# A change to a kernel

A Trainium2 kernel in Tile for eight cores. Each change is traced through the code before it is run; then its result is given, and at the end why.

## The inputs

From the reference program:

~~~python
kernel_name = 'mk_seq_preln_d2_jaxref_r8_a04901'
~~~

The reference program's inputs, by name, type and shape, before any split over the cores:

~~~text
L0_attn_x: bfloat16 [4, 512, 256]
L0_attn_W_q: bfloat16 [256, 256]
L0_attn_W_k: bfloat16 [256, 256]
L0_attn_W_v: bfloat16 [256, 256]
L0_attn_W_o: bfloat16 [256, 256]
L0_ffn_Wr: bfloat16 [256, 12]
L0_ffn_br: bfloat16 [12]
L0_ffn_w1: bfloat16 [12, 256, 640]
L0_ffn_b1: bfloat16 [12, 640]
L0_ffn_w2: bfloat16 [12, 640, 256]
L0_ffn_b2: bfloat16 [12, 256]
L0_ffn_Wp1: bfloat16 [256, 128]
L0_ffn_bp1: bfloat16 [128]
L0_ffn_Wp2: bfloat16 [128, 1]
L0_ffn_bp2: bfloat16 [1]
L1_attn_kv_k: bfloat16 [32, 128, 256]
L1_attn_kv_v: bfloat16 [32, 128, 256]
L1_attn_Wq: bfloat16 [256, 256]
L1_attn_Wo: bfloat16 [256, 256]
L1_ffn_gate_w: bfloat16 [8, 256]
L1_ffn_w_gate: bfloat16 [8, 256, 176]
L1_ffn_w_up: bfloat16 [8, 256, 176]
L1_ffn_w_down: bfloat16 [8, 176, 256]
L1_ffn_shgate_w: bfloat16 [256]
L1_ffn_shw_gate: bfloat16 [256, 352]
L1_ffn_shw_up: bfloat16 [256, 352]
L1_ffn_shw_down: bfloat16 [352, 256]
~~~

## The kernel

This version passes the check below.

~~~python
import numpy as np
import concourse.bass as bass
import concourse.tile as tile
from concourse import mybir
from concourse.masks import make_identity
from contextlib import ExitStack
BF = mybir.dt.bfloat16
HF = mybir.dt.float16
F32 = mybir.dt.float32
I32 = mybir.dt.int32
ACT = mybir.ActivationFunctionType
OP = mybir.AluOpType
AX = mybir.AxisListType
GROUP = [list(range(8))]
NH = 1760
NT = 14
def input_shard_spec():
    return {"L0_attn_x": ("core_a", None, None)}
def kernel(tc, ins, outs):
    nc = tc.nc
    PE, V, A, G = nc.tensor, nc.vector, nc.scalar, nc.gpsimd
    ins = {k: v[tuple(slice(None) for _ in v.shape)] for k, v in ins.items()}
    x = ins["L0_attn_x"]
    out = outs[0][:, :, :]
    with ExitStack() as es:
        pf = es.enter_context(tc.psum_pool(name="pf", bufs=1))
        F = lambda s, d, n: pf.tile(s, d, name=n, tag="f", bufs=1)
        const = es.enter_context(tc.sbuf_pool(name="const", bufs=1))
        wp = es.enter_context(tc.sbuf_pool(name="wp", bufs=1))
        act = es.enter_context(tc.sbuf_pool(name="act", bufs=1))
        es2 = es.enter_context(ExitStack())
        early = es2.enter_context(tc.sbuf_pool(name="early", bufs=1))
        sp = es2.enter_context(tc.sbuf_pool(name="a0", bufs=1))
        kvp = es2.enter_context(tc.sbuf_pool(name="kvp", bufs=1))
        A.preload_act_table_set("natural_log_exp_and_others")
        quarter = nc.sync.snap(nc.sync.partition_id() % 4)
        xb = early.tile([128, 4, 2, 256], BF, name="xb")
        xo = x.rearrange("g (c p) d -> c p g d", p=128)
        for j in range(4):
            idx = quarter if j == 0 else nc.sync.snap((quarter + j) % 4)
            nc.sync.dma_start(out=xb[:, j, :, :], in_=xo[bass.ds(idx, 1)].rearrange("o p g d -> p (o g) d"))
        def load(name, shape, src, eng=nc.sync, dtype=BF, pool=None):
            t = (pool or wp).tile(shape, dtype, name=name)
            eng.dma_start(out=t[:], in_=src)
            return t
        kt2 = lambda a: a.rearrange("(k p) e -> p k e", p=128)
        wq = load("wq", [128, 2, 256], kt2(ins["L0_attn_W_q"]), nc.scalar, pool=early)
        wk = load("wk", [128, 2, 256], kt2(ins["L0_attn_W_k"]), nc.scalar, pool=early)
        wv = load("wv", [128, 2, 256], kt2(ins["L0_attn_W_v"]), nc.scalar, pool=early)
        wo = load("wo", [128, 2, 256], kt2(ins["L0_attn_W_o"]), nc.scalar, pool=early)
        kf = ins["L1_attn_kv_k"].rearrange("n b d -> (n b) d").rearrange("(p t) d -> p t d", t=32)
        vf = ins["L1_attn_kv_v"].rearrange("n b d -> (n b) d").rearrange("(p t) d -> p t d", t=32)
        kraw, vraw, w1, w2, bulk = [None] * 8, [None] * 8, [None] * 12, [None] * 12, []
        SYNC = mybir.DependencyInfo(mybir.DependencyClass.Sync, mybir.DependencyReason.DATA)
        def big(out_, in_):
            d = nc.sync.dma_start(out=out_, in_=in_)
            if len(bulk) >= 3:
                tc.add_manual_dep(d.ins, bulk[-3].ins.name, SYNC)
            if held:
                tc.add_manual_dep(d.ins, held.pop().ins.name, SYNC)
            bulk.append(d)
        held = []
        def hold(inst):
            held[:] = [inst]
        def load_kv(dst, src, c):
            t = kvp.tile([128, 4, 256], BF, name="kv", tag="kv", bufs=8)
            big(t[:], src[:, c * 4:(c + 1) * 4, :])
            dst[c] = t
        def load_w(e):
            w1[e] = wp.tile([128, 2, 640], BF, name=f"w1_{e}")
            big(w1[e][:], kt2(ins["L0_ffn_w1"][e]))
            w2[e] = wp.tile([128, 5, 256], BF, name=f"w2_{e}")
            big(w2[e][:], ins["L0_ffn_w2"][e].rearrange("(t p) h -> p t h", p=128))
        wr = load("wr", [128, 2, 12], kt2(ins["L0_ffn_Wr"]), nc.scalar)
        br = load("br", [1, 12], ins["L0_ffn_br"].rearrange("(o e) -> o e", o=1), nc.scalar)
        b1 = load("b1", [60, 128], ins["L0_ffn_b1"].rearrange("e (t p) -> (e t) p", p=128), nc.scalar)
        for c in range(4):
            load_kv(kraw, kf, c)
        for e in range(5):
            load_w(e)
        for e in range(5, 10):
            load_w(e)
        b2 = load("b2", [12, 256], ins["L0_ffn_b2"])
        wp1 = load("wp1", [128, 2, 128], kt2(ins["L0_ffn_Wp1"]))
        bp1 = load("bp1", [1, 128], ins["L0_ffn_bp1"].rearrange("(o p) -> o p", o=1))
        wp2 = load("wp2", [1, 128], ins["L0_ffn_Wp2"].rearrange("p o -> o p"))
        bp2 = load("bp2", [1, 1], ins["L0_ffn_bp2"].rearrange("(p o) -> p o", o=1))
        wq1 = load("wq1", [128, 2, 256], kt2(ins["L1_attn_Wq"]), pool=early)
        wo1 = load("wo1", [128, 2, 256], kt2(ins["L1_attn_Wo"]), pool=early)
        gw = load("gw", [8, 256], ins["L1_ffn_gate_w"], pool=early)
        shg = load("shg", [1, 256], ins["L1_ffn_shgate_w"].rearrange("(o d) -> o d", o=1), pool=early)
        idf = const.tile([128, 128], F32, name="idf")
        make_identity(nc, idf[:])
        idb = const.tile([128, 128], BF, name="idb")
        G.tensor_copy(idb[:], idf[:])
        idh = const.tile([128, 128], HF, name="idh")
        idi = G.tensor_copy(idh[:], idf[:])
        onesf = const.tile([128, 128], F32, name="onesf")
        V.memset(onesf[:], 1.0)
        epst = const.tile([128, 1], F32, name="epst")
        V.memset(epst[:], 1e-5)
        parm = const.tile([128, 2], F32, name="parm")
        V.reduce_sum(parm[:], idf[:].rearrange("p (a b d) -> p b a d", b=2, d=16), axis=AX.XY)
        sel9f = const.tile([9, NT * 128], BF, name="sel9f")
        vp = wp.tile([128, 32, 16, 32], BF, name="vp")
        with tc.issue_after(idi.ins):
            G.memset(sel9f[:], 1.0)
            G.affine_select(out=sel9f[:, 0:1408].rearrange("k (e i) -> k e i", e=8), in_=sel9f[:, 0:1408].rearrange("k (e i) -> k e i", e=8),
                            compare_op=OP.is_equal, fill=0.0, base=0, pattern=[[-1, 8], [0, 176]], channel_multiplier=1)
            G.affine_select(out=sel9f[:, 1408:1792], in_=sel9f[:, 1408:1792],
                            compare_op=OP.is_equal, fill=0.0, base=-8, pattern=[[0, 384]], channel_multiplier=1)
            for c in range(4):
                G.memset(vp[:, c * 8:(c + 1) * 8, :, 16:32], 1.0)
        def rstd(var, n, pool, nm):
            ln = pool.tile([128, n, 1], F32, name=f"ln{nm}")
            A.activation(ln[:], var, ACT.Ln, bias=epst[:])
            rs = pool.tile([128, n, 1], F32, name=f"rs{nm}")
            ex = A.activation(rs[:], ln[:], ACT.Exp, scale=-0.5)
            return rs, ex
        def ln_stats(xs, pool, nm):
            n = len(xs)
            mv = pool.tile([128, n, 2], F32, name=f"mv{nm}")
            for i, xx in enumerate(xs):
                st = pool.tile([128, 6], F32, name=f"st{nm}{i}")
                V.bn_stats(st[:], xx)
                V.bn_aggr(mv[:, i, :], st[:])
            return mv
        def ln_apply(xs, outs_, mv, pool, nm, act_from=99):
            n = len(xs)
            rs, ex = rstd(mv[:, :, 1:2], n, pool, nm)
            if act_from < n:
                nb = pool.tile([128, n, 1], F32, name=f"nb{nm}")
                V.scalar_tensor_tensor(nb[:], mv[:, :, 0:1], -1.0, rs[:], OP.mult, OP.mult)
            for i, xx in enumerate(xs):
                if i < act_from:
                    V.tensor_scalar(outs_[i], xx, mv[:, i, 0:1], rs[:, i, :], OP.subtract, OP.mult)
                else:
                    A.activation(outs_[i], xx, ACT.Identity, bias=nb[:, i, :], scale=rs[:, i, :])
            return ex
        kT1 = act.tile([128, 2, 4096], BF, name="kT1")
        mine8 = act.tile([8, 128], F32, name="mine8")
        wp2b = act.tile([128, 128], F32, name="wp2b")
        thr = act.tile([128, 1], F32, name="thr")
        vbase = nc.vector.snap((nc.vector.partition_id() // 4) * 4)
        x1 = act.tile([128, 2, 256], F32, name="x1")
        x2 = act.tile([128, 2, 256], F32, name="x2")
        acc = act.tile([128, 2, 256], F32, name="acc")
        xTb = act.tile([128, 2, 2, 128], HF, name="xTb")
        mwf = act.tile([128, 2, 12], F32, name="mwf")
        mwT = act.tile([12, 2, 128], HF, name="mwT")
        qe = act.tile([128, 2, 2, 2, 128], HF, name="qe")
        b1T = act.tile([128, 60], F32, name="b1T")
        wqT = act.tile([128, 2, 256], BF, name="wqT")
        woT = act.tile([128, 2, 256], BF, name="woT")
        g9 = act.tile([128, 2, 9], F32, name="g9")
        wp1f = act.tile([128, 2, 128], F32, name="wp1f")
        on = act.tile([128, 2, 256], HF, name="on")
        def moe_up(g, ph):
            hrs = [act.tile([128, 5, 128], HF, name="hr", tag="hr", bufs=12) for _ in range(12)]
            jobs = []
            for q in range(3):
                jobs += [[(e, t) for t in range(4)] for e in range(4 * q, 4 * q + 4)] + [[(e, 4) for e in range(4 * q, 4 * q + 4)]]
            for job in jobs:
                hp = ph([128, 4, 128], F32, "hp")
                for i, (e, t) in enumerate(job):
                    for k in range(2):
                        PE.matmul(hp[:, i, :], w1[e][:, k, t * 128:(t + 1) * 128], xTb[:, g, k, :], start=(k == 0), stop=(k == 1))
                for i, (e, t) in enumerate(job):
                    bb = b1T[:, e * 5 + t:e * 5 + t + 1]
                    if i % 2 == 0:
                        A.activation(hrs[e][:, t, :], hp[:, i, :], ACT.Relu, bias=bb)
                    else:
                        V.tensor_scalar(hrs[e][:, t, :], hp[:, i, :], bb, 0.0, OP.add, OP.max)
            return hrs
        def moe_down(g, hrs, py):
            for e in range(12):
                yp = py([128, 256], F32, "yp")
                for t in range(5):
                    PE.matmul(yp[:], hrs[e][:, t, :], w2[e][:, t, :], start=(t == 0), stop=(t == 4))
                if e == 0:
                    V.tensor_scalar(acc[:, g, :], yp[:], mwf[:, g, e:e + 1], None, OP.mult)
                else:
                    V.scalar_tensor_tensor(acc[:, g, :], yp[:], mwf[:, g, e:e + 1], acc[:, g, :], OP.mult, OP.add)
                if e == 6:
                    bp = py([128, 256], F32, "bp")
                    PE.matmul(bp[:], mwT[:, g, :], b2[:], start=True, stop=True)
                    V.tensor_add(acc[:, g, :], bp[:], acc[:, g, :])
        def moe(g, ph, py):
            def relu(hr, t, src, e):
                bb = b1T[:, e * 5 + t:e * 5 + t + 1]
                V.tensor_scalar(hr[:, t, :], src, bb, 0.0, OP.add, OP.max)
            def up(dst, e, t):
                for k in range(2):
                    PE.matmul(dst, w1[e][:, k, t * 128:(t + 1) * 128], xTb[:, g, k, :], start=(k == 0), stop=(k == 1))
            def scale_add(src, e):
                if e == 0:
                    V.tensor_scalar(acc[:, g, :], src, mwf[:, g, e:e + 1], None, OP.mult)
                else:
                    V.scalar_tensor_tensor(acc[:, g, :], src, mwf[:, g, e:e + 1], acc[:, g, :], OP.mult, OP.add)
            prev = None
            for e in range(13):
                if e < 12:
                    hr = act.tile([128, 5, 128], HF, name="hr", tag="hr", bufs=12)
                    hp = ph([128, 4, 128], F32, "hp")
                    for t in range(4):
                        up(hp[:, t, :], e, t)
                    yield
                    for t in range(4):
                        relu(hr, t, hp[:, t, :], e)
                    yield
                yp = py([128, 512], F32, "yp")
                if e < 12:
                    up(yp[:, 256:384], e, 4)
                if prev is not None:
                    for t in range(5):
                        PE.matmul(yp[:, 0:256], prev[:, t, :], w2[e - 1][:, t, :], start=(t == 0), stop=(t == 4))
                if e == 12:
                    PE.matmul(yp[:, 256:512], mwT[:, g, :], b2[:], start=True, stop=True)
                yield
                if e < 12:
                    relu(hr, 4, yp[:, 256:384], e)
                if prev is not None:
                    scale_add(yp[:, 0:256], e - 1)
                if e == 12:
                    V.tensor_add(acc[:, g, :], yp[:, 256:512], acc[:, g, :])
                prev = hr
                yield
        gate_mm = []
        def gate_q(g, pt_, sp, idle):
            pT = pt_([128, 2], F32, "pT")
            for k in range(2):
                PE.matmul(pT[:, k:k + 1], acc[:, g, k * 128:(k + 1) * 128], onesf[:, 0:1], start=True, stop=True)
            yield
            pTs = sp.tile([128, 2], F32, name=f"pTs{g}")
            V.tensor_scalar(pTs[:], pT[:], 1.0 / 512.0, None, OP.mult)
            yield
            z1 = pt_([1, 128], F32, "z1")
            for k in range(2):
                PE.matmul(z1[:], pTs[:, k:k + 1], wp1f[:, k, :], start=(k == 0), stop=(k == 1))
            yield
            zm = sp.tile([1, 128], F32, name=f"zm{g}")
            V.scalar_tensor_tensor(zm[:], bp1[:], 0.25, z1[:], OP.mult, OP.add)
            yield
            zall = sp.tile([8, 128], F32, name=f"zall{g}")
            with tc.collective(replica_groups=GROUP, shared_outs=[zall[:]], sems=1) as cc:
                (recv,) = cc.sems
                cc.remote_dma_broadcast_einops(zall[:], zm[:], remote_sem=recv, repeat="R p f -> S (R p) f")
                cc.wait_inc(recv, 16, acquire=[zall[:]])
            xs = sp.tile([128, 256], F32, name=f"xs{g}")
            V.tensor_add(xs[:], acc[:, g, :], x1[:, g, :])
            for _ in range(idle):
                yield
            zb = pt_([128, 128], F32, "zb")
            gate_mm.append(PE.matmul(zb[:], mine8[:], zall[:], start=True, stop=True))
            yield
            zs = sp.tile([128, 128], F32, name=f"zs{g}")
            gp = sp.tile([128, 1], F32, name=f"gp{g}")
            V.scalar_tensor_tensor(zs[:], zb[:], 0.0, wp2b[:], OP.max, OP.mult, accum_out=gp[:])
            V.tensor_scalar(gp[:], gp[:], thr[:], -0.8, OP.is_gt, OP.mult)
            V.scalar_tensor_tensor(x2[:, g, :], acc[:, g, :], gp[:], xs[:], OP.mult, OP.add)
            mv = ln_stats([x2[:, g, :]], sp, f"c{g}")
            yield
            yield
            xn2 = sp.tile([128, 256], HF, name=f"xn2{g}")
            ln_apply([x2[:, g, :]], [xn2[:]], mv, sp, f"c{g}")
            yield
            tp = pt_([128, 2, 128], HF, "tpx")
            for k in range(2):
                PE.transpose(tp[:, k, :], xn2[:, k * 128:(k + 1) * 128], idh[:])
            yield
            xT2 = sp.tile([128, 2, 128], HF, name=f"xT2{g}")
            V.tensor_copy(xT2[:], tp[:])
            yield
            qp = pt_([128, 2, 128], F32, "qp")
            for hf in range(2):
                for k in range(2):
                    PE.matmul(qp[:, hf, :], wqT[:, k, hf * 128:(hf + 1) * 128], xT2[:, k, :], start=(k == 0), stop=(k == 1))
            yield
            V.tensor_scalar(qe[:, g, :, 0, :], qp[:], parm[:, 0:1], None, OP.mult)
            if g == 0:
                A.activation(qe[:, g, :, 1, :], qp[:], ACT.Copy, scale=parm[:, 1:2])
            else:
                V.tensor_scalar(qe[:, g, :, 1, :], qp[:], parm[:, 1:2], None, OP.mult)
            yield
        def ffn(g, ph, sp, tail):
            tp = ph([128, 2, 128], HF, "tpo")
            for k in range(2):
                PE.transpose(tp[:, k, :], on[:, g, k * 128:(k + 1) * 128], idh[:])
            yield
            onT = sp.tile([128, 2, 128], HF, name="onT")
            V.tensor_copy(onT[:], tp[:])
            yield
            xp = ph([128, 256], F32, "xp")
            for k in range(2):
                PE.matmul(xp[:], onT[:, k, :], woT[:, k, :], start=(k == 0), stop=(k == 1))
            yield
            x3 = sp.tile([128, 256], F32, name="x3")
            V.tensor_add(x3[:], xp[:], x2[:, g, :])
            mv = ln_stats([x3[:]], sp, "d")
            yield
            yield
            xn3 = sp.tile([128, 256], F32, name="xn3")
            ex = ln_apply([x3[:]], [xn3[:]], mv, sp, "d")
            yield
            tp = ph([128, 2, 128], F32, "tpf")
            for k in range(2):
                PE.transpose(tp[:, k, :], xn3[:, k * 128:(k + 1) * 128], idf[:])
            yield
            xTb3 = sp.tile([128, 2, 128], HF, name="xTb3")
            xTf = sp.tile([128, 2, 128], F32, name="xTf")
            V.tensor_copy(xTf[:], tp[:])
            V.tensor_copy(xTb3[:], tp[:])
            yield
            lp = ph([128, 9], F32, "lp")
            for k in range(2):
                PE.matmul(lp[:], xTf[:, k, :], g9[:, k, :], start=(k == 0), stop=(k == 1))
            yield
            lg = sp.tile([128, 9], F32, name="lg")
            V.tensor_copy(lg[:], lp[:])
            m8 = sp.tile([128, 8], F32, name="m8")
            V.max(m8[:], lg[:, 0:8])
            nm = sp.tile([128, 1], F32, name="nm")
            V.tensor_scalar(nm[:], m8[:, 0:1], -1.0, None, OP.mult)
            cf = sp.tile([128, 8], F32, name="cf")
            V.tensor_scalar(cf[:], lg[:, 0:8], m8[:, 1:2], None, OP.is_ge)
            yield
            yield
            ex = sp.tile([128, 8], F32, name="ex")
            exi = A.activation(ex[:], lg[:, 0:8], ACT.Exp, bias=nm[:])
            if tail:
                with tc.issue_after(exi.ins):
                    A.preload_act_table_set("silu_and_others")
            sg = sp.tile([128, 1], F32, name="sg")
            A.activation(sg[:], lg[:, 8:9], ACT.Tanh, scale=0.5)
            s2 = sp.tile([128, 1], F32, name="s2")
            V.scalar_tensor_tensor(cf[:], ex[:], 1.0, cf[:], OP.mult, OP.mult, accum_out=s2[:])
            V.reciprocal(s2[:], s2[:])
            cmb = sp.tile([128, 9], HF, name="cmb")
            w = 1.0 if tail else 0.5
            V.tensor_scalar(cmb[:, 0:8], cf[:], s2[:], w, OP.mult, OP.mult)
            V.tensor_scalar(cmb[:, 8:9], sg[:], 0.5 * w, 0.5 * w, OP.mult, OP.add)
            yield
            ctp = ph([9, 128], HF, "ctp")
            PE.transpose(ctp[:], cmb[:], idh[:])
            yield
            cT = sp.tile([9, 128], HF, name="cT")
            V.tensor_copy(cT[:], ctp[:])
            yield
            cbs = sp.tile([128, NT, 128], HF, name="cbs")
            for c in range(4):
                n = min(4, NT - c * 4)
                cb = ph([128, n, 128], F32, "cb")
                for i in range(n):
                    PE.matmul(cb[:, i, :], sel9f[:, (c * 4 + i) * 128:(c * 4 + i + 1) * 128], cT[:], start=True, stop=True)
                yield
                V.tensor_copy(cbs[:, c * 4:c * 4 + n, :], cb[:])
                yield
            h3 = sp.tile([128, NT, 128], HF, name="h3")
            step = 2 if tail else 1
            for t0 in range(0, NT, step):
                gu = ph([128, 2, step, 128], F32, "gu")
                rs = [128 if t0 + i < 13 else 96 for i in range(step)]
                for i in range(step):
                    t = t0 + i
                    cs = slice(t * 128, t * 128 + rs[i])
                    for k in range(2):
                        PE.matmul(gu[0:rs[i], 0, i, :], wg[:, k, cs], xTb3[:, k, :], start=(k == 0), stop=(k == 1))
                    for k in range(2):
                        PE.matmul(gu[0:rs[i], 1, i, :], wu[:, k, cs], xTb3[:, k, :], start=(k == 0), stop=(k == 1))
                yield
                parts = [(0, step, rs[0])] if len(set(rs)) == 1 else [(0, 1, 128), (1, 2, 96)]
                for a, b, r in parts:
                    sl = slice(t0 + a, t0 + b)
                    th_ = sp.tile([128, 2, 128], HF, name="th", tag="th", bufs=7)
                    if tail:
                        A.activation(th_[0:r, a:b, :], gu[0:r, 0, a:b, :], ACT.Silu)
                        V.tensor_mul(h3[0:r, sl, :], th_[0:r, a:b, :], gu[0:r, 1, a:b, :])
                    else:
                        A.activation(th_[0:r, a:b, :], gu[0:r, 0, a:b, :], ACT.Tanh, scale=0.5)
                        h1 = sp.tile([128, 2, 128], HF, name="h1", tag="h1", bufs=2)
                        V.scalar_tensor_tensor(h1[0:r, a:b, :], th_[0:r, a:b, :], 1.0, gu[0:r, 0, a:b, :], OP.add, OP.mult)
                        V.tensor_mul(h3[0:r, sl, :], h1[0:r, a:b, :], gu[0:r, 1, a:b, :])
                    V.tensor_mul(h3[0:r, sl, :], h3[0:r, sl, :], cbs[0:r, sl, :])
                yield
            yo = ph([128, 256], F32, "yo")
            for t in range(NT):
                r = 128 if t < 13 else 96
                PE.matmul(yo[:], h3[0:r, t, :], wd[0:r, t, :], start=(t == 0), stop=(t == NT - 1))
                if t in (4, 9):
                    yield
                    yield
            yield
            x4 = sp.tile([128, 256], BF, name="x4")
            V.tensor_add(x4[:], yo[:], x3[:])
            ev = sp.tile([128, 8, 256], BF, name="ev")
            with tc.collective(replica_groups=GROUP, shared_outs=[ev[:]], sems=1) as cc:
                (recv,) = cc.sems
                cc.remote_dma_broadcast_einops(ev[:], x4[:], remote_sem=recv, repeat="R p f -> S p R f")
                cc.wait_inc(recv, 16, acquire=[ev[:]])
            ov = out.rearrange("(a b) (c p) d -> b p a c d", b=2, p=128)
            for a in range(2):
                nc.sync.dma_start(out=ov[g, :, a], in_=ev[:, a * 4:(a + 1) * 4, :])
            yield
        with tc.psum_pool(name="pre", bufs=1) as ps:
            T = lambda shape, dt, name: ps.tile(shape, dt, name=name, tag="t", bufs=2)
            M = lambda shape, dt, name: ps.tile(shape, dt, name=name, tag="m", bufs=3)
            K = lambda shape, dt, name: ps.tile(shape, dt, name=name, tag="k", bufs=2)
            xn = sp.tile([128, 2, 4, 256], HF, name="xn")
            for g in range(2):
                xs_ = [xb[:, j, g, :] for j in range(4)]
                mv = ln_stats(xs_, sp, f"a{g}")
                ln_apply(xs_, [xn[:, g, j, :] for j in range(4)], mv, sp, f"a{g}", act_from=2)
            wT = {}
            for nm, w in (("q", wq), ("k", wk), ("v", wv)):
                tp = T([128, 2, 256], BF, "tpw")
                for k in range(2):
                    for e in range(2):
                        PE.transpose(tp[:, e, k * 128:(k + 1) * 128], w[:, k, e * 128:(e + 1) * 128], idb[:])
                wT[nm] = sp.tile([128, 2, 256], BF, name=f"w{nm}T")
                A.copy(wT[nm][:], tp[:])
            wa = sp.tile([128, 2, 256], HF, name="wa")
            wvo = sp.tile([128, 2, 256], HF, name="wvo")
            for dst, l, r in ((wa, wT["q"], wT["k"]), (wvo, wT["v"], wo)):
                mp = M([128, 2, 256], F32, "mpw")
                for d in range(2):
                    for e in range(2):
                        PE.matmul(mp[:, d, :], l[:, e, d * 128:(d + 1) * 128], r[:, e, :], start=(e == 0), stop=(e == 1))
                A.copy(dst[:], mp[:])
            wrf = sp.tile([128, 2, 12], F32, name="wrf")
            brf = sp.tile([1, 12], F32, name="brf")
            brb = sp.tile([128, 12], F32, name="brb")
            st = sp.tile([128, 2, 24], F32, name="stt")
            def ktrans(c):
                for k in range(2):
                    ktp = K([128, 512], BF, "ktp")
                    for j in range(4):
                        PE.transpose(ktp[:, j * 128:(j + 1) * 128], kraw[c][:, j, k * 128:(k + 1) * 128], idb[:])
                    if k == 0 or c < 4:
                        A.copy(kT1[:, k, c * 512:(c + 1) * 512], ktp[:])
                    else:
                        V.tensor_copy(kT1[:, k, c * 512:(c + 1) * 512], ktp[:])
            def l0(g):
                xnT = sp.tile([128, 2, 512], HF, name=f"xnT{g}")
                tp = T([128, 2, 4, 128], HF, "tpx")
                for k in range(2):
                    for j in range(4):
                        PE.transpose(tp[:, k, j, :], xn[:, g, j, k * 128:(k + 1) * 128], idh[:])
                V.tensor_copy(xnT[:, 0, :], tp[:, 0, :, :].rearrange("p j t -> p (j t)"))
                A.copy(xnT[:, 1, :], tp[:, 1, :, :].rearrange("p j t -> p (j t)"))
                yield
                qp = M([128, 2, 128], F32, "qp0")
                for d in range(2):
                    for k in range(2):
                        PE.matmul(qp[:, d, :], wa[:, k, d * 128:(d + 1) * 128], xnT[:, k, 0:128], start=(k == 0), stop=(k == 1))
                q2 = sp.tile([128, 2, 128], HF, name=f"q2{g}")
                V.tensor_copy(q2[:], qp[:])
                yield
                s = M([128, 512], F32, "s0")
                for k in range(2):
                    PE.matmul(s[:], q2[:, k, :], xnT[:, k, :], start=(k == 0), stop=(k == 1))
                nmx = sp.tile([128, 1], F32, name=f"nmx{g}")
                V.reduce_max(nmx[:], s[:], axis=AX.X)
                V.tensor_scalar(nmx[:], nmx[:], -1.0 / 16.0, None, OP.mult)
                p0 = sp.tile([128, 4, 128], HF, name=f"p0{g}")
                zz = sp.tile([128, 1], F32, name=f"zz{g}")
                A.activation(p0[:].rearrange("p j t -> p (j t)"), s[:], ACT.Exp, bias=nmx[:], scale=1.0 / 16.0, accum_out=zz[:])
                rz = sp.tile([128, 1], F32, name=f"rz{g}")
                V.reciprocal(rz[:], zz[:])
                yield
                tp = T([128, 4, 128], HF, "tpp")
                for j in range(4):
                    PE.transpose(tp[:, j, :], p0[:, j, :], idh[:])
                pT0 = sp.tile([128, 4, 128], HF, name=f"pT0{g}")
                V.tensor_copy(pT0[:], tp[:])
                yield
                ox = M([128, 2, 128], F32, "ox")
                for d in range(2):
                    for j in range(4):
                        PE.matmul(ox[:, d, :], xn[:, g, j, d * 128:(d + 1) * 128], pT0[:, j, :], start=(j == 0), stop=(j == 3))
                oxs = sp.tile([128, 2, 128], HF, name=f"oxs{g}")
                A.copy(oxs[:], ox[:])
                yield
                o0 = M([128, 256], F32, "o0")
                for d in range(2):
                    PE.matmul(o0[:], oxs[:, d, :], wvo[:, d, :], start=(d == 0), stop=(d == 1))
                V.scalar_tensor_tensor(x1[:, g, :], o0[:], rz[:], xb[:, 0, g, :], OP.mult, OP.add)
                yield
                xn1 = sp.tile([128, 256], F32, name=f"xn1{g}")
                mv = ln_stats([x1[:, g, :]], sp, f"b{g}")
                ln_apply([x1[:, g, :]], [xn1[:]], mv, sp, f"b{g}")
                tp = T([128, 2, 128], F32, "tpf")
                for k in range(2):
                    PE.transpose(tp[:, k, :], xn1[:, k * 128:(k + 1) * 128], idf[:])
                xTf = sp.tile([128, 2, 128], F32, name=f"xTf0{g}")
                V.tensor_copy(xTf[:], tp[:])
                A.copy(xTb[:, g, :, :], tp[:])
                yield
                lp = T([128, 12], F32, "lp")
                for k in range(2):
                    PE.matmul(lp[:], xTf[:, k, :], wrf[:, k, :], start=(k == 0), stop=(k == 1))
                lg = sp.tile([128, 12], F32, name=f"lg0{g}")
                V.tensor_add(lg[:], lp[:], brb[:])
                m8 = sp.tile([128, 8], F32, name=f"m80{g}")
                V.max(m8[:], lg[:])
                nm = sp.tile([128, 1], F32, name=f"nm0{g}")
                V.tensor_scalar(nm[:], m8[:, 0:1], -1.0, None, OP.mult)
                ex = sp.tile([128, 12], F32, name=f"ex0{g}")
                z = sp.tile([128, 1], F32, name=f"z0{g}")
                A.activation(ex[:], lg[:], ACT.Exp, bias=nm[:], accum_out=z[:])
                V.tensor_scalar(st[:, g, 12:24], lg[:], m8[:, 2:3], None, OP.is_ge)
                rz2 = sp.tile([128, 1], F32, name=f"rz2{g}")
                V.reciprocal(rz2[:], z[:])
                V.tensor_scalar(ex[:], ex[:], -1.0, None, OP.add)
                sl = sp.tile([128, 12], F32, name=f"sl0{g}")
                A.activation(sl[:], ex[:], ACT.Exp, scale=rz2[:])
                s3 = sp.tile([128, 1], F32, name=f"s3{g}")
                V.scalar_tensor_tensor(st[:, g, 0:12], sl[:], 1.0, st[:, g, 12:24], OP.mult, OP.mult, accum_out=s3[:])
                V.reciprocal(s3[:], s3[:])
                V.tensor_scalar(st[:, g, 0:12], st[:, g, 0:12], s3[:], None, OP.mult)
                yield
            gens = [l0(0), l0(1)]
            step = 0
            live = [0, 1]
            started = [True, False]
            while live:
                for g in list(live):
                    if g == 1 and step < 1:
                        continue
                    try:
                        next(gens[g])
                    except StopIteration:
                        live.remove(g)
                if step == 0:
                    V.tensor_copy(wrf[:], wr[:])
                    V.tensor_copy(brf[:], br[:])
                    bp_ = T([128, 12], F32, "brp")
                    PE.matmul(bp_[:], onesf[0:1, :], brf[:], start=True, stop=True)
                    V.tensor_copy(brb[:], bp_[:])
                if step == 2:
                    btp = T([128, 60], BF, "btp")
                    PE.transpose(btp[:], b1[:], idb[0:60, 0:60])
                    V.tensor_copy(b1T[:], btp[:])
                if step in (2, 4, 6, 7):
                    ktrans((2, 4, 6, 7).index(step))
                step += 1
            sps = T([1, 24], F32, "sps")
            for g in range(2):
                PE.matmul(sps[:], onesf[:, 0:1], st[:, g, :], start=(g == 0), stop=(g == 1))
            mine = sp.tile([1, 24], F32, name="mine")
            every = sp.tile([8, 24], F32, name="every")
            V.tensor_copy(mine[:], sps[:])
            with tc.collective(replica_groups=GROUP, shared_outs=[every[:]], sems=1) as cc:
                (recv,) = cc.sems
                cc.remote_dma_broadcast_einops(every[:], mine[:], remote_sem=recv, repeat="R p f -> S (R p) f")
                cc.wait_inc(recv, 16, acquire=[every[:]])
            wps = T([128, 24], F32, "wps")
            got = PE.matmul(wps[:], onesf[0:8, :], every[:], start=True, stop=True)
            hold(got)
            for e in range(10, 12):
                load_w(e)
            for c in range(4, 8):
                load_kv(kraw, kf, c)
            for c in range(4):
                load_kv(vraw, vf, c)
            hrs = moe_up(0, M)
            web = sp.tile([128, 12], F32, name="web")
            V.tensor_scalar(web[:], wps[:, 12:24], 1.0, None, OP.max)
            V.reciprocal(web[:], web[:])
            V.tensor_mul(web[:], web[:], wps[:, 0:12])
            for g in range(2):
                V.tensor_mul(mwf[:, g, :], st[:, g, 12:24], web[:])
            def vcopy(c):
                G.tensor_copy(vp[:, c * 4:(c + 1) * 4, :, 0:16], vraw[c][:].rearrange("p t (h d) -> p t h d", d=16))
            def prep():
                V.tensor_copy(wp1f[:], wp1[:])
                row = sp.tile([1, 264], F32, name="row")
                V.memset(row[:, 0:8], 0.0)
                V.memset(row[:, bass.ds(vbase, 4)], 1.0)
                V.tensor_copy(row[:, 8:136], wp2[:])
                V.tensor_scalar(row[:, 136:137], bp2[:], -1.0, float(np.log(7.0 / 3.0)), OP.mult, OP.add)
                tp = T([128, 129], F32, "tpg")
                PE.matmul(tp[:], onesf[0:1, :], row[:, 8:137], start=True, stop=True)
                V.tensor_copy(wp2b[:], tp[:, 0:128])
                V.tensor_copy(thr[:], tp[:, 128:129])
                tp = T([8, 128], F32, "tpm")
                PE.matmul(tp[:], row[:, 0:8], onesf[0:1, :], start=True, stop=True)
                V.tensor_copy(mine8[:], tp[:])
                yield
                for c in range(4):
                    vcopy(c)
                for dst, w in ((wqT, wq1), (woT, wo1)):
                    tp = T([128, 2, 256], BF, "tpw1")
                    for jt in range(2):
                        for it in range(2):
                            PE.transpose(tp[:, it, jt * 128:(jt + 1) * 128], w[:, jt, it * 128:(it + 1) * 128], idb[:])
                    V.tensor_copy(dst[:], tp[:])
                    yield
                tp = T([128, 2, 10], BF, "tp9")
                for k in range(2):
                    PE.transpose(tp[:, k, 0:8], gw[:, k * 128:(k + 1) * 128], idb[0:8, 0:8])
                    PE.transpose(tp[:, k, 8:9], shg[:, k * 128:(k + 1) * 128], idb[0:1, 0:1])
                V.tensor_copy(g9[:], tp[:, :, 0:9])
                yield
            mtp = T([12, 2, 128], F32, "mtp")
            for g in range(2):
                PE.transpose(mtp[:, g, :], mwf[:, g, :], idf[:])
            V.tensor_copy(mwT[:], mtp[:])
            moe_down(0, hrs, K)
            for _ in prep():
                pass
            moe_b = moe(1, F, F)
            done = object()
            for n, _ in enumerate(gate_q(0, T, act, 0)):
                if n == 3:
                    for c in range(4, 8):
                        ktrans(c)
                    for _ in range(12):
                        next(moe_b)
                if n == 4:
                    hold(gate_mm[0])
                    for c in range(4, 8):
                        load_kv(vraw, vf, c)
                        vcopy(c)
        es2.close()
        sp = es.enter_context(tc.sbuf_pool(name="a3", bufs=1, reuse_waits="tile"))
        fw = es.enter_context(tc.sbuf_pool(name="fw", bufs=1, reuse_waits="tile"))
        wg = fw.tile([128, 2, NH], BF, name="wg")
        wu = fw.tile([128, 2, NH], BF, name="wu")
        for e in range(8):
            big(wg[:, :, e * 176:(e + 1) * 176], kt2(ins["L1_ffn_w_gate"][e]))
            big(wu[:, :, e * 176:(e + 1) * 176], kt2(ins["L1_ffn_w_up"][e]))
        big(wg[:, :, 1408:], kt2(ins["L1_ffn_shw_gate"]))
        big(wu[:, :, 1408:], kt2(ins["L1_ffn_shw_up"]))
        wd = fw.tile([128, NT, 256], BF, name="wd")
        big(wd[:, 0:11, :], ins["L1_ffn_w_down"].rearrange("e h d -> (e h) d").rearrange("(t p) d -> p t d", p=128))
        big(wd[:, 11:13, :], ins["L1_ffn_shw_down"][0:256].rearrange("(t p) d -> p t d", p=128))
        big(wd[0:96, 13, :], ins["L1_ffn_shw_down"][256:352])
        with tc.psum_pool(name="pS", bufs=1, reuse_waits="tile") as ps, \
                tc.manual_schedule(engines={mybir.EngineType.PE, mybir.EngineType.Activation, mybir.EngineType.DVE}):
            og = {}
            def scores(g, hg, kq):
                hf, par = hg // 2, hg % 2
                s = [ps.tile([128, 2, 512], F32, name="s", tag="s", bufs=3) for _ in range(2)]
                for kk in range(4):
                    kt = kq * 4 + kk
                    for j in range(4):
                        PE.matmul(s[j // 2][:, j % 2, kk * 128:(kk + 1) * 128], kT1[j * 32:(j + 1) * 32, hf, kt * 128:(kt + 1) * 128],
                                  qe[j * 32:(j + 1) * 32, g, hf, par, :], start=True, stop=True, tile_position=(j * 32, 0))
                return s
            def expo(s):
                p = sp.tile([128, 2, 512], BF, name="p", tag="p", bufs=6)
                A.activation(p[:], s[:], ACT.Exp, scale=0.25)
                return p
            def pv(g, hg, kq, p):
                hf, par = hg // 2, hg % 2
                if kq == 0:
                    og[g, hg] = ps.tile([128, 128], F32, name="og", tag="og", bufs=1)
                o = og[g, hg]
                for kk in range(4):
                    kt = kq * 4 + kk
                    for j in range(4):
                        PE.matmul(o[j * 32:(j + 1) * 32, :], vp[:, kt, hf * 8 + 2 * j + par, :], p[j // 2][:, j % 2, kk * 128:(kk + 1) * 128],
                                  start=(kt == 0), stop=(kt == 31), tile_position=(0, j * 32))
            osbs = {}
            def take(g, hg, kq):
                if kq == 7:
                    osbs[hg] = sp.tile([128, 128], F32, name="osb", tag="osb", bufs=4)
                    V.tensor_copy(osbs[hg][:], og[g, hg][:])
            def norm(g, ph, hgs):
                n = len(hgs)
                ot = ph([128, n, 4, 32], F32, "ot")
                for i, hg in enumerate(hgs):
                    PE.transpose(ot[:, i, :, :].rearrange("p h d -> p (h d)"), osbs[hg][:], idf[:])
                yield
                zr = sp.tile([128, 4, 4, 1], F32, name="zr", tag="zr", bufs=2)
                V.reciprocal(zr[:, 0:n], ot[:, :, :, 16:17])
                for i, hg in enumerate(hgs):
                    V.tensor_mul(on[:, g, :].rearrange("p (f j b d) -> p f b j d", f=2, j=4, b=2)[:, hg // 2, hg % 2], ot[:, i, :, 0:16],
                                 zr[:, i].to_broadcast([128, 4, 16]))
                yield
            def filler():
                yield from moe_b
                yield from gate_q(1, F, act, 5)
            def later():
                yield from norm(0, F, (0, 1, 2, 3))
                yield from ffn(0, F, sp, False)
                yield from norm(1, F, (0, 1, 2))
            units = [(g, hg, kq) for g in range(2) for hg in range(4) for kq in range(8)]
            fill = filler()
            s = scores(*units[0])
            p = [expo(s[0]), expo(s[1])]
            for u, unit in enumerate(units):
                if u == 31:
                    for _ in fill:
                        pass
                if u == 32:
                    fill = later()
                if u + 1 < len(units):
                    s = scores(*units[u + 1])
                next(fill, done)
                pv(*unit, p)
                take(*unit)
                if u + 1 < len(units):
                    p = [expo(s[0])]
                    next(fill, done)
                    p.append(expo(s[1]))
                else:
                    for _ in fill:
                        pass
        with tc.psum_pool(name="pt4", bufs=6, reuse_waits="tile") as ps:
            W = lambda s, d, n: ps.tile(s, d, name=n, tag="f4", bufs=6)
            for _ in norm(1, W, (3,)):
                pass
            for _ in ffn(1, W, sp, True):
                pass
~~~

## The check

Each version is built for the chip and then run in the instruction-level simulator with its race detector on. The run must end, and the outputs must be finite and agree with the reference within bounds. A version can fail by a data race, a semaphore race, a deadlock, NaN or inf, wrong values, a read of memory that it has not written, or a refusal by the build. The simulator fills memory that was never written with NaN and refuses most reads of bytes that still belong to an earlier tile. Tile gives a tile its slot at its first write; tiles of one tag take their slots in the order in which the code first writes them, while other ready work may be reordered; a deadlock over slots is found when the kernel is built. The race detector takes semaphore waits and drains, with what follows from them, as order. Queue order serves between TensorE's matmuls and transposes, except in the row-tile case below; on another engine it does not order a compute instruction's write after an earlier compute instruction's read, whatever the distance. It also counts as data races, when nothing orders them, two engines on one PSUM bank and 32-partition quadrant, reads included; two matmuls from different row tiles of one tiling mode into one bank and quadrant; and two Pool instructions in which different Q7 cores both read or both write the same 16 partitions, the cores being counted from each operand's start partition. A wait on an engine's compute instruction covers its earlier compute instructions. Most reads of SBUF or PSUM bytes last written under another tensor's name are refused, padding included.

## Change 1, to the kernel above

~~~diff
--- before.py
+++ after.py
@@ -14,6 +14,7 @@
 GROUP = [list(range(8))]
 NH = 1760
 NT = 14
+Z_MIN, Z_MAX = 1e-25, 1e32
 def input_shard_spec():
     return {"L0_attn_x": ("core_a", None, None)}
 def kernel(tc, ins, outs):
@@ -155,6 +156,7 @@
         g9 = act.tile([128, 2, 9], F32, name="g9")
         wp1f = act.tile([128, 2, 128], F32, name="wp1f")
         on = act.tile([128, 2, 256], HF, name="on")
+        x4 = act.tile([128, 2, 256], BF, name="x4")
         def moe_up(g, ph):
             hrs = [act.tile([128, 5, 128], HF, name="hr", tag="hr", bufs=12) for _ in range(12)]
             jobs = []
@@ -371,7 +373,7 @@
                 parts = [(0, step, rs[0])] if len(set(rs)) == 1 else [(0, 1, 128), (1, 2, 96)]
                 for a, b, r in parts:
                     sl = slice(t0 + a, t0 + b)
-                    th_ = sp.tile([128, 2, 128], HF, name="th", tag="th", bufs=7)
+                    th_ = sp.tile([128, 2, 128], HF, name="th", tag="th", bufs=4)
                     if tail:
                         A.activation(th_[0:r, a:b, :], gu[0:r, 0, a:b, :], ACT.Silu)
                         V.tensor_mul(h3[0:r, sl, :], th_[0:r, a:b, :], gu[0:r, 1, a:b, :])
@@ -390,17 +392,17 @@
                     yield
                     yield
             yield
-            x4 = sp.tile([128, 256], BF, name="x4")
-            V.tensor_add(x4[:], yo[:], x3[:])
+            V.tensor_add(x4[:, g, :], yo[:], x3[:])
+            yield
+        def send(g):
             ev = sp.tile([128, 8, 256], BF, name="ev")
             with tc.collective(replica_groups=GROUP, shared_outs=[ev[:]], sems=1) as cc:
                 (recv,) = cc.sems
-                cc.remote_dma_broadcast_einops(ev[:], x4[:], remote_sem=recv, repeat="R p f -> S p R f")
+                cc.remote_dma_broadcast_einops(ev[:], x4[:, g, :], remote_sem=recv, repeat="R p f -> S p R f")
                 cc.wait_inc(recv, 16, acquire=[ev[:]])
             ov = out.rearrange("(a b) (c p) d -> b p a c d", b=2, p=128)
             for a in range(2):
                 nc.sync.dma_start(out=ov[g, :, a], in_=ev[:, a * 4:(a + 1) * 4, :])
-            yield
         with tc.psum_pool(name="pre", bufs=1) as ps:
             T = lambda shape, dt, name: ps.tile(shape, dt, name=name, tag="t", bufs=2)
             M = lambda shape, dt, name: ps.tile(shape, dt, name=name, tag="m", bufs=3)
@@ -662,6 +664,62 @@
                         PE.matmul(o[j * 32:(j + 1) * 32, :], vp[:, kt, hf * 8 + 2 * j + par, :], p[j // 2][:, j % 2, kk * 128:(kk + 1) * 128],
                                   start=(kt == 0), stop=(kt == 31), tile_position=(0, j * 32))
             osbs = {}
+            okc = sp.tile([128, 2, 2], F32, name="okc")
+            V.memset(okc[:], 0.0)
+            def check(g, zr, hgs):
+                t = sp.tile([128, 16], F32, name="okt", tag="okt", bufs=2)
+                n = 4 * len(hgs)
+                V.tensor_scalar(t[:, 0:n], zr, 1.0 / Z_MAX, None, OP.is_ge)
+                V.scalar_tensor_tensor(t[:, 0:n], zr, 1.0 / Z_MIN, t[:, 0:n], OP.is_le, OP.mult, accum_out=okc[:, g, hgs[-1] // 3:hgs[-1] // 3 + 1] if g else okc[:, 0, 0:1])
+            def unsafe(g, ph):
+                tot = ph([1, 2], F32, "tot")
+                PE.matmul(tot[:], onesf[:, 0:1], okc[:, g, :], start=True, stop=True)
+                yield
+                ts = sp.tile([1, 2], F32, name="ts", tag="ts", bufs=2)
+                c = sp.tile([1, 1], F32, name="tc", tag="tc", bufs=2)
+                V.tensor_scalar(ts[:], tot[:], 1.0, None, OP.mult, OP.add, accum_out=c[:])
+                fl = sp.tile([1, 1], I32, name="fl", tag="fl", bufs=2)
+                V.tensor_scalar(fl[:], c[:], 2047.5, None, OP.is_lt)
+                flags[g] = fl
+                yield
+            flags = {}
+            def exact(g, ph, po):
+                for hf in range(2):
+                    for par in range(2):
+                        for j in range(4):
+                            h = hf * 8 + 2 * j + par
+                            rows = slice(j * 32, (j + 1) * 32)
+                            def sc(c):
+                                s = ph([128, 2, 512], F32, "xs")
+                                for i in range(2):
+                                    PE.matmul(s[:, i, :], qe[rows, g, hf, par, :], kT1[rows, hf, (2 * c + i) * 512:(2 * c + i + 1) * 512],
+                                              start=True, stop=True, tile_position=(j * 32, 0))
+                                return s
+                            mx = sp.tile([128, 4], F32, name="xmx", tag="xmx", bufs=2)
+                            for c in range(4):
+                                V.reduce_max(mx[:, c:c + 1], sc(c)[:], axis=AX.XY)
+                            nb = sp.tile([128, 1], F32, name="xnb", tag="xnb", bufs=2)
+                            V.reduce_max(nb[:], mx[:], axis=AX.X)
+                            V.tensor_scalar(nb[:], nb[:], -0.25, None, OP.mult)
+                            o = po([128, 17], F32, "xo")
+                            for c in range(4):
+                                s = sc(c)
+                                p = sp.tile([128, 8, 128], BF, name="p", tag="p", bufs=6)
+                                A.activation(p[:].rearrange("p a q -> p (a q)"), s[:].rearrange("p i k -> p (i k)"), ACT.Exp, bias=nb[:], scale=0.25)
+                                tp = ph([128, 8, 128], BF, "xt")
+                                for a in range(8):
+                                    PE.transpose(tp[:, a, :], p[:, a, :], idb[:])
+                                pT = sp.tile([128, 8, 128], BF, name="p", tag="p", bufs=6)
+                                V.tensor_copy(pT[:], tp[:])
+                                for a in range(8):
+                                    PE.matmul(o[:], pT[:, a, :], vp[:, c * 8 + a, h, 0:17], start=(c == 0 and a == 0), stop=(c == 3 and a == 7))
+                            zi = sp.tile([128, 1], F32, name="xzi", tag="xzi", bufs=2)
+                            V.reciprocal(zi[:], o[:, 16:17])
+                            V.tensor_scalar(on[:, g, h * 16:(h + 1) * 16], o[:, 0:16], zi[:], None, OP.mult)
+            def redo(g, ph, po, n):
+                reg = nc.values_load(flags[g][0:1, 0:1], min_val=0, max_val=1)
+                with tc.If(reg > 0):
+                    exact(g, ph, po)
             def take(g, hg, kq):
                 if kq == 7:
                     osbs[hg] = sp.tile([128, 128], F32, name="osb", tag="osb", bufs=4)
@@ -674,6 +732,7 @@
                 yield
                 zr = sp.tile([128, 4, 4, 1], F32, name="zr", tag="zr", bufs=2)
                 V.reciprocal(zr[:, 0:n], ot[:, :, :, 16:17])
+                check(g, zr[:, 0:n].rearrange("p a b o -> p (a b o)"), hgs)
                 for i, hg in enumerate(hgs):
                     V.tensor_mul(on[:, g, :].rearrange("p (f j b d) -> p f b j d", f=2, j=4, b=2)[:, hg // 2, hg % 2], ot[:, i, :, 0:16],
                                  zr[:, i].to_broadcast([128, 4, 16]))
@@ -683,7 +742,13 @@
                 yield from gate_q(1, F, act, 5)
             def later():
                 yield from norm(0, F, (0, 1, 2, 3))
+                yield from unsafe(0, F)
+                yield
+                yield
+                redo(0, lambda s, d, n: ps.tile(s, d, name=n, tag="s", bufs=3), F, 4)
                 yield from ffn(0, F, sp, False)
+                send(0)
+                yield
                 yield from norm(1, F, (0, 1, 2))
             units = [(g, hg, kq) for g in range(2) for hg in range(4) for kq in range(8)]
             fill = filler()
@@ -711,5 +776,15 @@
             W = lambda s, d, n: ps.tile(s, d, name=n, tag="f4", bufs=6)
             for _ in norm(1, W, (3,)):
                 pass
+            for _ in unsafe(1, F):
+                pass
             for _ in ffn(1, W, sp, True):
                 pass
+        with tc.psum_pool(name="pt5", bufs=3, reuse_waits="tile") as ps:
+            W = lambda s, d, n: ps.tile(s, d, name=n, tag="f5", bufs=3)
+            reg = nc.values_load(flags[1][0:1, 0:1], min_val=0, max_val=1)
+            with tc.If(reg > 0):
+                exact(1, W, F)
+                for _ in ffn(1, W, sp, True):
+                    pass
+        send(1)
~~~

### Trace

1. The diff in order.
- `Z_MIN, Z_MAX = 1e-25, 1e32`: constants.
- `x4` moves to `act` as [128,2,256] BF, 1024 B.
- Tag `th`: 7 buffers to 4, 512 B each.
- `ffn` now ends by writing `x4[:, g, :]`. The broadcast, `ev` and the output DMAs move to `send(g)`.
- New SBUF tiles `okc`, `okt`, `ts`, `tc`, `fl`, `xmx`, `xnb`, `xzi`. New functions `check`, `unsafe`, `exact`, `redo`.
- `norm` calls `check`. `later` gains `unsafe(0)`, two yields, `redo(0)`, `send(0)` and a third yield after it.
- The tail gains `unsafe(1, F)`, a pool `pt5` with an `If` around `exact` and `ffn(1)`, and `send(1)`.

2. Space, late phase, bytes per partition padded to 32. `const` 5184. `wp`: 61440 + 32768 + 1920 = 96128. `act`: fixed tiles with x4 32736, hr 15360, `gate_q` 2 × 3776 = 7552; 55648 in all. `fw`: 7040 + 7040 + 7168 = 21248. `a3`: p 12288, osb 2048, zr 128, ffn with ev 19104, new tiles 544; 34112. The total is 212320 against about 208 KiB. The old layout sums to 212800 the same way, so the late phase shrinks.

3. Space, early phase, where x4 adds 1024 without the `th` saving. 5184 + 96128 + 55648 = 156960; `early` 11264; `kvp` 16384; `a0` 4096 + 512 + 3072 + 2048 + 416 + 15488 + 1312 = 26944. The total is 211552, leaving about 1,300. It fits.

4. PSUM. `pS`: tag `s`, 3 × 2 banks, plus `og` 1, plus `pf` 1, is 8. `pt4`: 6 + 1. `pt5`: `xs` [128,2,512] F32 takes 2 banks, × 3 is 6, plus `pf` 1, is 7. `xt` is 8·128·2 = 2048 B, one bank. All fit.

5. Is the `th` cut a slot problem? Each `th_` is written by ACT and read by the DVE lines that follow directly, so four slots recycle in order.

6. `check`. For g=0, `hgs` has four entries, n=16, accumulating into `okc[:, 0, 0:1]`; the conditional picks that branch because g is 0. `okc[:, 0, 1]` stays at the memset 0. For g=1, (0,1,2) gives 2//3=0 with n=12, and (3,) gives 3//3=1 with n=4. Both groups sum to 16·128 = 2048, against `2047.5`. The bounds 1e-32 and 1e25 on the reciprocal are ordinary fp32. For in-range data the flag is 0.

7. `unsafe`. The matmul is [128,1] by [128,2] to `tot` [1,2], all fp32. `V.tensor_scalar(ts[:], tot[:], 1.0, None, OP.mult, OP.add, accum_out=c[:])` has one PSUM input; read as op1 being the reducing op, it gives 2048. The builder's treatment of this form is not printed. `fl` is int32 0 or 1 with two slots, so `flags[1]` does not displace `flags[0]`. The bank of `F` was released by the DVE reads of `ot`.

8. Where does `redo(0)` fall? `later` starts at u=32 with two `next` calls per unit: 1 and 2 are `norm`, 3 and 4 `unsafe`, 5 and 6 bare. The 7th is the first call of u=35, after `s = scores(units[36])` and before `pv(35)`. Two `s` tiles are live, one slot is free. Can `exact` run on one slot? `sc(c)` writes one tile, `reduce_max` reads it, the next reuses it; in the second pass `xs` is read by ACT before `xt` is first written, and `xt` is read by the copy before the next `xs`. One slot suffices if slots come from a free pool; strict rotation would land on the live `s[0]`. Slots are taken from a free pool at first write, which closes this. Tag `p` holds two live tiles of six, leaving four for `p` and `pT`.

9. PSUM state across the If. The group of `og` (1,0) is open, in its own bank. `exact` writes the `s` banks and `pf`, so no `first_mm` clear reaches `og`; the Trainium skill's PSUM page bounds the clear to the bank written. Within `xs`, i=0 and i=1 use separate banks, and reuse by another row tile follows a DVE or ACT read that waits on the earlier matmuls. `xo` starts only at c=0, a=0 and stops at c=3, a=7, while transposes write other banks.

10. Maths of `exact`. Key tile 8c+a matches `kT1` column (2c+i)·512 and `vp[:, c * 8 + a, h]`. Head h = 8hf+2j+par gives h·16 = hf·128 + j·32 + par·16, the layout `norm` writes. `vp[..., 16]` is the 1.0 column. The mask in `qe` selects the half of the 32 rows. It is correct if taken.

11. Does the extra yield count upset `norm(1, F, (0, 1, 2))`, which would pick a stale `osbs`? `ffn(0)` yields 12 up to `ex`, 14 by `cT`, 22 after `cb`, 50 after 14 tiles, 54 in the `yo` loop, 55, 56. So `later` has 2+2+2+56 = 62 before `send(0)`. Call 63 is the first of u=63; call 64 comes in the drain after `take(1,3,7)`. `osbs[0..2]` of g=1 were taken by u=55. They are fresh.

12. `send`. The broadcast of `x4[:, 0, :]` and the later write of `x4[:, 1, :]` touch disjoint columns. `ev` has one slot; the second collective acquires it after the two output DMAs of the first, as tracked dependencies. No collective stands inside an `If`, so cores with different flags still meet at the same sends.

13. The tail `If`. `ffn(1)` runs unconditionally first, so `x4[:, 1, :]` is written either way. The rerun reads `x2`, `qe`, `kT1`, `vp` and weights that nothing overwrote, and is idempotent. The Exp after the silu set needs a table reload in the block; the Trainium skill's ScalarE page says the back end puts a load before each activation that needs one. Whether the builder accepts `preload_act_table_set` or `manual_schedule` together with `If` is not printed. Semaphores across the branch are generated, none written by hand.

14. Weighing: no step reached a failure. The riskiest new access is the `s` slots used by `exact` at u=35, closed by allocation from free slots with one tile needed at a time. What remains is builder acceptance of the `If` inside the manual schedule and of the accumulating `tensor_scalar`. The forecast is that the version passes.

Verdict before the run: it passes the check (chance of passing: 72 in 100).

### Result

The version deadlocked.

~~~text
concourse.bass_interp.DeadlockException: Deadlock detected!
Tile xs_2852 (needed by I-2850, BassTileConditionalBlock from kernel.py::721) is waiting for a slot of tag 's' of pool 'pS' (bufs=3); only 2 of that tag's slots are held (by s_2818, s_2819), but this control-flow block can't start until as many are free as its body uses.
If the tiles on a line above must be live at the same time, raise bufs= for their tag or give some of them another tag.
Core 0, ins I-4772, InstMatmult from kernel.py::290 deadlocked waiting for instruction I-3090, InstTensorScalarPtr from kernel.py::718 to complete in instruction I-4772
Core 0, ins I-4772, InstMatmult from kernel.py::290 deadlocked waiting for instruction I-3330, InstTensorScalarPtr from kernel.py::718 to complete in instruction I-4772
Core 0, ins I-4772, InstMatmult from kernel.py::290 deadlocked waiting for instruction I-4688, InstMatmult from kernel.py::715 to start in instruction I-4772
Core 0, ins I-4772, InstMatmult from kernels/tile_own_d965dfa6e
~~~

## Trying a fix

The message names the `tc.If` block of `redo(0)` and tag `s` of pool `pS`, `bufs=3`: `s_2818` and `s_2819` are held. Call 7 of `fill` falls in u=35, after `scores(*units[36])` and before its `expo` calls, so both tiles stay live and one slot is free. The block starts only when the slots its body uses are free; step 8 counted tile by tile. Moving `redo(0)` into `later` at that call set it off. I-4772's waits on lines 718 and 715 are likely consequences. Tag `p` has the same slip: `pv(35)` has not run, so two of six are held while the body cycles through `p` and `pT`. A repair needs both tags empty. Only a pipeline break between units supplies that; SBUF has about 500 bytes left, too few for own `p` slots. The tail block starts with its tags free.

~~~diff
--- before.py
+++ after.py
@@ -746,5 +746,4 @@
                 yield
                 yield
-                redo(0, lambda s, d, n: ps.tile(s, d, name=n, tag="s", bufs=3), F, 4)
                 yield from ffn(0, F, sp, False)
                 send(0)
@@ -761,10 +760,15 @@
                 if u == 32:
                     fill = later()
-                if u + 1 < len(units):
+                if u + 1 < len(units) and u != 34:
                     s = scores(*units[u + 1])
                 next(fill, done)
                 pv(*unit, p)
                 take(*unit)
-                if u + 1 < len(units):
+                if u == 34:
+                    next(fill, done)
+                    redo(0, lambda s, d, n: ps.tile(s, d, name=n, tag="s", bufs=3), F, 4)
+                    s = scores(*units[u + 1])
+                    p = [expo(s[0]), expo(s[1])]
+                elif u + 1 < len(units):
                     p = [expo(s[0])]
                     next(fill, done)
~~~

After `pv(34)` no `s` or `p` tile is live, and `tot` has been read, so all slots of `s`, `p` and `f` come free before the block. Calls 5 and 6 are the bare yields; call 7 still starts `ffn(0)`, so yield counts and space stay the same. The open `og` has its own tag and bank. The remaining risk is a second fault hidden behind the deadlock, in the first block or in the tail block with its table sets. Chance of passing: 70 in 100.

The patched version passed the check.

The run confirms that with units 34 and 35 split no slot cycle remains; it was not run on a chip. The patch cures the fault, giving up the overlap of `pv(34)` with unit 35's exponentials, flag set or not. "Moving `redo(0)`": the change adds it. "Only a pipeline break" and "needs both tags empty" are too strong: the message itself names another tag as a way out, and slots of `s` and `p` set apart under tags that only `exact` uses would not be held by `scores` and `expo` at entry.

## Why change 1 failed

The deciding rule comes from the message: a control-flow block starts only when as many slots of a tag are free as its body uses. The live tiles are freed by `expo(s[0])` and `expo(s[1])`, traced after the block, and under `tc.manual_schedule`, with ACT among its engines, they do not move ahead of it. Before the change the kernel had no `tc.If`, so slots could be recycled tile by tile.

On a chip. The build stops while the instructions are being ordered, so no program exists and nothing reaches a chip.

The trace in hindsight. Step 8 went wrong. It found the right place and the right occupancy ("Two `s` tiles are live, one slot is free"), then closed with "Slots are taken from a free pool at first write, which closes this." That treats the body of `exact` as straight-line code. The lines `with tc.If(reg > 0):` and `exact(g, ph, po)`, the tag with `bufs=3`, and the `expo` calls placed after `next(fill, done)` showed the cycle.

The same step passed tag `p` by counting "four for `p` and `pT`", which is doubtful under the block rule. The patched version empties both tags at once, so its pass does not tell whether `p` alone would block. Step 4 added up banks but did not ask which slots are live at the block. Step 14 named the riskiest access correctly and accepted the same wrong closing reason.

To carry over. When a `tc.If` block is placed where tiles are live, list for each tag its body uses the tiles live at entry, and ask whether their last readers are held behind the block, as a manual schedule holds those traced after it on the engines it lists. Where, as with tag `s` here, the body uses no tile of the tag from outside the block, slots it would recycle one at a time in straight-line code must already be free at entry, as many as the body uses, as the message puts it.
